# A change to a kernel

A Trainium2 kernel in raw Bass. Each change is traced through the code before it is run; then its result is given, and at the end why.

## The inputs

The reference program's inputs, by name, type and shape:

~~~text
x: float32 [32, 56, 512]
ctx_4096: float32 [32, 1500, 512]
L0_xattn_Wq: float32 [512, 512]
L0_xattn_bq: float32 [512]
L0_xattn_Wk: float32 [512, 512]
L0_xattn_bk: float32 [512]
L0_ffn_sign: float32 [512, 512]
L0_ffn_scale: float32 []
~~~

## The kernel

This version passes the check below. Lines that stand in the diff are not repeated here, as marked.

~~~python
from contextlib import ExitStack
import concourse.bass as bass
from concourse import mybir
F32 = mybir.dt.float32
F32R = mybir.dt.float32r
ALU = mybir.AluOpType
ACT = mybir.ActivationFunctionType
AX_X = mybir.AxisListType.X
HALF = 64
QUAD = 32
QUADS = 4
GROUPS = 3
AHEAD = 10
LOW = -1e30
def xattn_ffn_kernel(nc, x, ctx_in, Wq, bq, Wk, bk, sign, scale, out):
    B, T, D = x.shape
    S = ctx_in.shape[1]
    STEPS = B // 2
    C = D // 128
    J = D // QUAD
    KT_N = 12
    Q = S // KT_N
    KPG = KT_N // GROUPS
    GK = KPG * Q
    R = HALF + T
    SCALE = float(D) ** -0.5
    EPS = 1e-5
    MAIN = Q // 16 * 16
    REST = Q - (QUADS - 1) * QUAD
    GAPS = QUAD - REST
    assert Q * KT_N == S and 96 < Q < 128 and T <= HALF and STEPS % 2 == 0 and 6 <= AHEAD <= J
    x_v = x.rearrange("(n b) t d -> n b t d", b=2)
    out_v = out.rearrange("(n b) t d -> n b t d", b=2)
    ctx_rows = ctx_in.rearrange("b s d -> (b s) d")
    with ExitStack() as stack:
        def sb(name, shape):
            return stack.enter_context(nc.sbuf_tensor(name, shape, F32))
        def sb_r(name, shape):
            return stack.enter_context(nc.sbuf_tensor(name, shape, F32R))
        def pb(name, shape):
            return stack.enter_context(nc.psum_tensor(name, shape, F32))
        def sem(name):
            return stack.enter_context(nc.semaphore(name))
        keys = [sb(f"keys{i}", [128, 2, KT_N, D]) for i in range(2)]
# ... lines 45 to 67 stand in the diff
        eps = sb("eps", [128, 1])
        x_norm = sb("x_norm", [128, D])
        x_res = sb("x_res", [128, D])
        xn = sb("xn", [128, D])
        xnT = sb("xnT", [128, C, 2, T])
        crow = [sb(f"crow{i}", [128, 1]) for i in range(2)]
        qT = sb("qT", [128, QUADS, C, 2, T])
        gmax = sb("gmax", [128, QUADS])
        smax = sb("smax", [128, 1])
        cmax = sb("cmax", [128, 1])
        ebias = sb("ebias", [128, 1])
        gsum = sb("gsum", [128, GROUPS])
# ... lines 80 to 88 stand in the diff
        x1nT_high = sb_r("x1nT_high", [128, C, R])
        x1nT_low = sb_r("x1nT_low", [128, C, R])
        xstat = sb("xstat", [128, 6])
        xmv = sb("xmv", [128, 2])
        xvar = sb("xvar", [128, 1])
        xrstd = sb("xrstd", [128, 1])
        ystat = sb("ystat", [128, 6])
        ymv = sb("ymv", [128, 2])
        yvar = sb("yvar", [128, 1])
        yrstd = sb("yrstd", [128, 1])
        scores = pb("scores", [128, QUADS, 512])
        bank_a = pb("bank_a", [128, 512])
# ... lines 101 to 111 stand in the diff
        out_stored = sem("out_stored")
# ... lines 113 to 135 stand in the diff
        xmv_ready = sem("xmv_ready")
        xvar_ready = sem("xvar_ready")
        xrstd_ready = sem("xrstd_ready")
        xn_ready = sem("xn_ready")
        crow_ready = sem("crow_ready")
        xT_full = sem("xT_full")
# ... lines 142 to 147 stand in the diff
        cmax_ready = sem("cmax_ready")
        ebias_ready = sem("ebias_ready")
        exp_ready = sem("exp_ready")
        rsum_ready = sem("rsum_ready")
        rinv_ready = sem("rinv_ready")
        probsT_full = sem("probsT_full")
        probsT_copied = sem("probsT_copied")
        attended_group = sem("attended_group")
        x1_ready = sem("x1_ready")
        ystat_ready = sem("ystat_ready")
        ymv_ready = sem("ymv_ready")
        yvar_ready = sem("yvar_ready")
        yrstd_ready = sem("yrstd_ready")
        x1n_ready = sem("x1n_ready")
        yT_full = sem("yT_full")
        y_high_ready = sem("y_high_ready")
        y_low_ready = sem("y_low_ready")
        ffn_full = sem("ffn_full")
        result_ready = sem("result_ready")
        block = stack.enter_context(nc.Block())
        def over_steps(engine, step):
            step(0, 0, 0)
            with engine.Fori(0, STEPS // 2 - 2) as i:
                step(i * 2 + 1, 1, i)
                step(i * 2 + 2, 0, i + 1)
            step(STEPS - 3, 1, STEPS // 2 - 2)
            step(STEPS - 2, 0, STEPS // 2 - 1)
            step(STEPS - 1, 1, STEPS // 2 - 1)
        def is_first(p):
            return isinstance(p, int) and p == 0
        def is_last(p, back=0):
# ... lines 179 to 186 stand in the diff
                        src = ctx_rows[at:at + GK, :].rearrange("(q k) d -> q (k d)", k=KPG)
                        sp.dma_start(dst[0:MAIN], src[0:MAIN]).then_inc(keys_loaded[par], 16)
# ... lines 189 to 195 stand in the diff
                    sp.dma_start(dst[b * HALF:b * HALF + T, :], src[b]).then_inc(loaded, 16)
            def store(p):
# ... lines 198 to 220 stand in the diff
                    load_x(p, x_res, x_res_loaded)
                if not is_last(p, 1):
                    sp.wait_ge(xn_ready, p + 2)
                    load_x(p + 2, x_norm, x_norm_loaded)
                if not is_first(p):
                    sp.wait_ge(result_ready, p)
                    store(p - 1)
                if not is_last(p, 1):
                    for g in range(GROUPS):
                        sp.wait_ge(attended_group, p * GROUPS + g + 1)
                        load_keys(p + 2, par, g)
            over_steps(sp, step)
            sp.wait_ge(result_ready, STEPS)
            store(STEPS - 1)
            sp.wait_ge(out_stored, 32 * STEPS)
        @block.gpsimd
        def _(pool):
            nc.gpsimd.memset(ones[:], 1.0).then_inc(consts_ready, 1)
            nc.gpsimd.memset(x_norm[:], 0.0).then_inc(x_zeroed, 1)
            nc.gpsimd.memset(x_res[:], 0.0).then_inc(x_zeroed, 1)
            nc.gpsimd.memset(ident[:], 0.0).then_inc(ident_zero, 1)
            nc.gpsimd.memset(minus_half[:], -0.5).then_inc(consts_ready, 1)
            nc.gpsimd.memset(eps[:], EPS).then_inc(consts_ready, 1)
            pool.wait_ge(ident_zero, 1)
            nc.gpsimd.affine_select(out=ident[:], in_=ident[:], compare_op=ALU.not_equal, fill=1.0, base=0,
                                    pattern=[[-1, 128]], channel_multiplier=1).then_inc(consts_ready, 1)
            pool.wait_ge(consts_ready, 3)
            def x_rstd(p):
                pool.wait_ge(xmv_ready, p + 1)
                nc.gpsimd.tensor_tensor(xvar[0:R, :], xmv[0:R, 1:2], eps[0:R, :], ALU.add).then_inc(xvar_ready, 1)
                pool.wait_ge(xvar_ready, p + 1)
                nc.gpsimd.tensor_tensor(xrstd[0:R, :], xvar[0:R, :], minus_half[0:R, :],
                                        ALU.pow).then_inc(xrstd_ready, 1)
            def y_rstd(p):
                pool.wait_ge(ymv_ready, p + 1)
                nc.gpsimd.tensor_tensor(yvar[0:R, :], ymv[0:R, 1:2], eps[0:R, :], ALU.add).then_inc(yvar_ready, 1)
                pool.wait_ge(yvar_ready, p + 1)
                nc.gpsimd.tensor_tensor(yrstd[0:R, :], yvar[0:R, :], minus_half[0:R, :],
                                        ALU.pow).then_inc(yrstd_ready, 1)
            x_rstd(0)
            x_rstd(1)
            def step(p, par, half):
                if not is_first(p):
                    y_rstd(p - 1)
                if not is_last(p, 1):
                    x_rstd(p + 2)
            over_steps(pool, step)
            y_rstd(STEPS - 1)
        @block.scalar
        def _(act):
            def copy(out_ap, in_ap):
                return nc.scalar.activation(out_ap, in_ap, ACT.Copy)
            def x_copy(p):
# ... lines 274 to 279 stand in the diff
                    f = (i + 2) % QUADS
                    copy(qT[QUAD * i:QUAD * (i + 2), 2, :, :, :],
                         qT[QUAD * f:QUAD * (f + 2), 0, :, :, :]).then_inc(q_spread_act, 1)
            def q_spread_odd(p):
                for s in (1, 3):
                    for i in range(QUADS):
                        f = (i + s) % QUADS
                        copy(qT[QUAD * i:QUAD * (i + 1), s, :, :, :],
                             qT[QUAD * f:QUAD * (f + 1), 0, :, :, :]).then_inc(q_spread_act, 1)
            def exps(p):
                act.wait_ge(ebias_ready, p + 1)
                for g in range(GROUPS):
                    nc.scalar.activation(
                        probs[0:R, KPG * g:KPG * (g + 1), :].rearrange("r k (i c) -> r i k c", c=QUAD),
                        scores[0:R, :, KPG * QUAD * g:KPG * QUAD * (g + 1)].rearrange("r i (k c) -> r i k c", c=QUAD),
                        ACT.Exp, bias=ebias[0:R, :], scale=1.0, accum_out=gsum[0:R, g:g + 1]).then_inc(exp_ready, 1)
            def probs_copy(p, g):
                bank = (bank_b[:, :], scores[:, 0, :], scores[:, 1, :])[g]
                act.wait_ge(probsT_full, p * GROUPS + g + 1)
                copy(probsT[0:Q, KPG * g:KPG * (g + 1), :],
                     bank[0:Q, 0:KPG * R].rearrange("q (k r) -> q k r", r=R)).then_inc(probsT_copied, 1)
            def y_high(p):
# ... lines 302 to 319 stand in the diff
                if not is_first(p):
                    y_high(p - 1)
                exps(p)
                if not is_last(p):
                    q_spread_two(p + 1)
                for g in range(GROUPS):
                    probs_copy(p, g)
                if not is_last(p):
                    q_spread_odd(p + 1)
            over_steps(act, step)
            y_high(STEPS - 1)
        @block.vector
        def _(dve):
            def turn(p, par, half, j):
                if not is_first(p):
                    dve.wait_ge(turned_used, (p - 1) * J + (j + 1))
                nc.vector.transpose(
                    turned[:, j, :, :, :].rearrange("p b k c -> p (b k) c"),
                    keys[par][:, :, :, QUAD * j:QUAD * (j + 1)].rearrange("p b k c -> p (b k) c")
# ... lines 339 to 347 stand in the diff
            def x_aggregate(p):
                nc.vector.bn_aggr(xmv[0:R, :], xstat[0:R, :]).then_inc(xmv_ready, 1)
            def x_normalise(p):
                dve.wait_ge(xrstd_ready, p + 1)
                if not is_first(p):
# ... lines 353 to 358 stand in the diff
                    dve.wait_ge(probsT_full, (p - 1) * GROUPS)
                nc.vector.tensor_tensor_reduce(out=cprod[0:R, :], in0=xn[0:R, :], in1=crep[0:R, :], scale=1.0,
                                               scalar=cconst[0:R, :], op0=ALU.mult, op1=ALU.add,
                                               accum_out=crow[par][0:R, :]).then_inc(crow_ready, 1)
            def q_add(p):
                dve.wait_ge(q_full, p + 1)
                nc.vector.tensor_tensor(qT[:, 0, :, :, :].rearrange("p c b t -> p c (b t)"),
                                        bank_c[:, 0:C * 2 * T].rearrange("p (c n) -> p c n", c=C),
                                        qbias[:, :].rearrange("p (c o) -> p c o", o=1).to_broadcast([128, C, 2 * T]),
                                        ALU.add).then_inc(q_copied, 1)
            def softmax_bias(p, par):
                dve.wait_ge(turned_used, p * J + J)
                nc.vector.reduce_max(gmax[0:R, :], scores[0:R, :, 0:KT_N * QUAD], AX_X).then_inc(gmax_ready, 1)
                dve.wait_ge(gmax_ready, p + 1)
                nc.vector.reduce_max(smax[0:R, :], gmax[0:R, :], AX_X).then_inc(smax_ready, 1)
                dve.wait_ge(smax_ready, p + 1)
                dve.wait_ge(crow_ready, p + 1)
                nc.vector.tensor_tensor(cmax[0:R, :], smax[0:R, :], crow[par][0:R, :], ALU.add).then_inc(cmax_ready, 1)
                dve.wait_ge(cmax_ready, p + 1)
                nc.vector.tensor_tensor(ebias[0:R, :], crow[par][0:R, :], cmax[0:R, :],
                                        ALU.subtract).then_inc(ebias_ready, 1)
            def row_sums(p):
                dve.wait_ge(exp_ready, (p + 1) * GROUPS)
                nc.vector.reduce_sum(rsum[0:R, :], gsum[0:R, :], AX_X).then_inc(rsum_ready, 1)
                dve.wait_ge(rsum_ready, p + 1)
                nc.vector.reciprocal(rinv[0:R, :], rsum[0:R, :]).then_inc(rinv_ready, 1)
            def residual(p):
                dve.wait_ge(attended_group, p * GROUPS + GROUPS)
                dve.wait_ge(rinv_ready, p + 1)
                dve.wait_ge(x_res_loaded, p * 32 + 32)
                nc.vector.scalar_tensor_tensor(out=x1[0:R, :], in0=attended[0:R, :], scalar=rinv[0:R, :],
                                               in1=x_res[0:R, :], op0=ALU.mult, op1=ALU.add).then_inc(x1_ready, 1)
            def x1_stats(p):
                dve.wait_ge(x1_ready, p + 1)
                nc.vector.bn_stats(ystat[0:R, :], x1[0:R, :]).then_inc(ystat_ready, 1)
            def x1_aggregate(p):
                nc.vector.bn_aggr(ymv[0:R, :], ystat[0:R, :]).then_inc(ymv_ready, 1)
            def x1_normalise(p):
                dve.wait_ge(yrstd_ready, p + 1)
                if not is_first(p):
                    dve.wait_ge(yT_full, p)
                    dve.wait_ge(out_stored, p * 32)
                nc.vector.tensor_scalar(x1n[0:R, :], x1[0:R, :], ymv[0:R, 0:1], yrstd[0:R, :],
                                        ALU.subtract, ALU.mult).then_inc(x1n_ready, 1)
            def y_low(p):
                dve.wait_ge(y_high_ready, p + 1)
                nc.vector.tensor_tensor(x1nT_low[:, :, :], bank_b[:, 0:C * R].rearrange("p (c r) -> p c r", c=C),
                                        x1nT_high[:, :, :].bitcast(F32), ALU.subtract).then_inc(y_low_ready, 1)
            def finish(p):
                dve.wait_ge(ffn_full, p + 1)
# ... lines 409 to 478 stand in the diff
                if not first:
                    finish(p - 1)
                row_sums(p)
                nxt = (p + 1, 1 - par, half + par)
                if not last:
                    turns(*nxt, (0, 1, 2, 3))
                if not is_last(p, 1):
                    x_stats(p + 2)
                    dve.wait_ge(xstat_ready, p + 3)
                if not last:
                    turns(*nxt, (4,))
                if not is_last(p, 1):
                    x_aggregate(p + 2)
                if not last:
                    turns(*nxt, (5, 6))
                if not is_last(p, 1):
                    x_normalise(p + 2)
                if not last:
                    turns(*nxt, (7,))
                if not is_last(p, 1):
                    c_column(p + 2, par)
                if not last:
                    turns(*nxt, range(8, AHEAD))
            over_steps(dve, step)
            p = STEPS - 1
            residual(p)
            x1_stats(p)
            dve.wait_ge(ystat_ready, p + 1)
            x1_aggregate(p)
            x1_normalise(p)
            y_low(p)
            finish(p)
        @block.tensor
        def _(pe):
            def transpose_x(p):
                pe.wait_ge(xn_ready, p + 1)
                for c in range(C):
                    mm = pe.transpose(bank_a[:, c * 128:c * 128 + R], xn[0:R, c * 128:(c + 1) * 128], ident[0:R, 0:R])
                mm.then_inc(xT_full, 1)
            def transpose_y(p):
                pe.wait_ge(x1n_ready, p + 1)
                for c in range(C):
                    mm = pe.transpose(bank_b[:, c * R:(c + 1) * R], x1n[0:R, c * 128:(c + 1) * 128], ident[0:R, 0:R])
                mm.then_inc(yT_full, 1)
# ... lines 523 to 531 stand in the diff
                    bank = (bank_b[:, :], scores[:, 0, :], scores[:, 1, :])[g]
                    pe.wait_ge(exp_ready, p * GROUPS + (1 if g == 0 else GROUPS))
                    for k in range(KPG):
# ... lines 535 to 541 stand in the diff
                    if g == GROUPS - 1 and not is_first(p):
                        pe.wait_ge(result_ready, p)
                    for k in range(KPG * g, KPG * (g + 1)):
                        for b in range(2):
                            mm = pe.matmul(attended[b * HALF:b * HALF + T, :], probsT[0:Q, k, b * HALF:b * HALF + T],
# ... lines 547 to 556 stand in the diff
                        rows = slice(QUAD * i, QUAD * (i + 1))
                        columns = scores[:, i, 0:KT_N * QUAD].rearrange("p (k c) -> p k c", c=QUAD)
                        for b in range(2):
                            mm = pe.matmul(columns[b * HALF:b * HALF + T, :, 0:n],
                                           qT[rows, (j - i) % QUADS, j // QUADS, b, :],
                                           turned[rows, j, b, :, 0:n], start=(j == 0), stop=(j == J - 1))
                    mm.then_inc(turned_used, 1)
            def feed_forward(p):
                pe.wait_ge(y_high_ready, p + 1)
                if is_first(p):
                    pe.wait_ge(signs_split, 1)
                for c in range(C):
                    pe.matmul(bank_a[0:R, :], x1nT_high[:, c, :], signs_high[:, c, :], start=(c == 0), stop=False)
                    pe.matmul(bank_a[0:R, :], x1nT_high[:, c, :], signs_low[:, c, :], start=False, stop=False)
                pe.wait_ge(y_low_ready, p + 1)
                for c in range(C):
                    mm = pe.matmul(bank_a[0:R, :], x1nT_low[:, c, :], signs_high[:, c, :], start=False,
                                   stop=(c == C - 1))
                mm.then_inc(ffn_full, 1)
            def keep_warm(bank, times):
# ... lines 577 to 609 stand in the diff
                score(p)
                if not last:
                    transpose_x(p + 1)
                if not first:
                    transpose_y(p - 1)
                if not last:
                    queries(p + 1)
                if not first:
                    feed_forward(p - 1)
                transpose_probs(p)
                attend(p, par)
            over_steps(pe, step)
            p = STEPS - 1
            keep_warm(scores[:, 0, :], 13)
            transpose_y(p)
            feed_forward(p)
_INS = ["x", "ctx_4096", "L0_xattn_Wq", "L0_xattn_bq", "L0_xattn_Wk", "L0_xattn_bk", "L0_ffn_sign", "L0_ffn_scale"]
def kernel(**inputs):
    import numpy as _np
    import concourse.bacc as _bacc
    from concourse import mybir as _mybir
    from concourse.bass_utils import run_bass_kernel_spmd as _run
    nc = _bacc.Bacc("TRN2", target_bir_lowering=False, num_devices=1)
    arrays, args = {}, []
    for name in _INS:
        a = _np.ascontiguousarray(inputs[name])
        if a.ndim == 0:
            a = a.reshape(1)
        arrays[f"in_{name}"] = a
        args.append(nc.dram_tensor(f"in_{name}", a.shape, _mybir.dt.from_np(a.dtype), kind="ExternalInput").ap())
    args.append(nc.dram_tensor("out_0", inputs["x"].shape, _mybir.dt.from_np(_np.dtype("float32")),
                               kind="ExternalOutput").ap())
    xattn_ffn_kernel(nc, *args)
    r = _run(nc, [arrays], core_ids=[0])
    return r.results[0]["out_0"]
~~~

## The check

Each version is built for the chip and then run in the instruction-level simulator with its race detector on. The run must end, and the outputs must be finite and agree with the reference within bounds. A version can fail by a data race, a semaphore race, a deadlock, NaN or inf, wrong values, a read of memory that it has not written, or a refusal by the build. The simulator fills memory that was never written with NaN and refuses most reads of bytes that still belong to an earlier tile.

## Change 1, to the kernel above

~~~diff
--- before.py
+++ after.py
@@ -45,23 +45,25 @@
         turned = sb("turned", [128, J, 2, KT_N, QUAD])
         wk = keys[1][:, 0, 0:C, :]
         wq = keys[1][:, 1, 0:C, :]
-        signs = keys[1][:, 0, KPG:KPG + C, :]
+        signs = keys[1][:, 1, KT_N - C:KT_N, :]
         wqk = sb("wqk", [128, C, D])
         qbias = sb("qbias", [128, C])
         crep = sb("crep", [128, D])
         cconst = sb("cconst", [128, 1])
-        bqc = sb("bqc", [128, C])
-        bkc = sb("bkc", [128, C])
+        smalls = sb("smalls", [128, 2 * C + 1])
+        bqc = smalls[:, 0:C]
+        bkc = smalls[:, C:2 * C]
+        gain = smalls[:, 2 * C:2 * C + 1]
         bprod = sb("bprod", [128, C])
         bsum = sb("bsum", [128, 1])
         signs_high = sb_r("signs_high", [128, C, D])
         signs_low = sb_r("signs_low", [128, C, D])
         gain_in = sb("gain_in", [1, 1])
-        gain = sb("gain", [128, 1])
         gabs = sb("gabs", [128, 1])
         gexp = sb("gexp", [128, 1])
         glog = sb("glog", [128, 1])
         softplus = sb("softplus", [128, 1])
+        unused = sb("unused", [128, 1])
         ones = sb("ones", [128, 128])
         ident = sb("ident", [128, 128])
         minus_half = sb("minus_half", [128, 1])
@@ -80,9 +82,12 @@
         rsum = sb("rsum", [128, 1])
         rinv = sb("rinv", [128, 1])
         probs = sb("probs", [128, KT_N, 128])
-        bkrep = probs[:, 0:C, :]
         cprod = probs[:, 0:D // 128, :].rearrange("p k c -> p (k c)")
         probsT = sb("probsT", [128, KT_N, R])
+        acc_k = probs[:, C:2 * C, :].rearrange("p k c -> p (k c)")
+        acc_q = probs[:, 2 * C:3 * C, :].rearrange("p k c -> p (k c)")
+        b_rows = (probsT[0:1, 0:6, :].rearrange("p k r -> p (k r)")[:, 0:D],
+                  probsT[0:1, 6:12, :].rearrange("p k r -> p (k r)")[:, 0:D])
         x1 = sb("x1", [128, D])
         x1n = sb("x1n", [128, D])
         result = x1n
@@ -101,11 +106,10 @@
         bank_b = pb("bank_b", [128, 512])
         bank_c = pb("bank_c", [128, 512])
         attended = pb("attended", [128, 512])
-        wk_loaded = sem("wk_loaded")
-        wq_loaded = sem("wq_loaded")
+        w_loaded = [sem(f"w_loaded{i}") for i in range(2)]
         b_loaded = sem("b_loaded")
         sign_loaded = sem("sign_loaded")
-        gain_loaded = sem("gain_loaded")
+        first_loaded = [sem(f"first_loaded{g}") for g in range(GROUPS)]
         keys_loaded = [sem(f"keys_loaded{i}") for i in range(2)]
         x_norm_loaded = sem("x_norm_loaded")
         x_res_loaded = sem("x_res_loaded")
@@ -113,23 +117,26 @@
         consts_ready = sem("consts_ready")
         ident_zero = sem("ident_zero")
         x_zeroed = sem("x_zeroed")
+        smalls_full = sem("smalls_full")
+        smalls_copied = sem("smalls_copied")
         bprod_ready = sem("bprod_ready")
         bsum_ready = sem("bsum_ready")
-        brep_ready = sem("brep_ready")
-        setup_small = sem("setup_small")
-        smalls_copied = sem("smalls_copied")
+        acc_k_ready = sem("acc_k_ready")
+        acc_q_ready = sem("acc_q_ready")
         setup_mm = sem("setup_mm")
-        wqk_act = sem("wqk_act")
-        wqk_dve = sem("wqk_dve")
-        psum_zeroed = sem("psum_zeroed")
+        wqk_copied = sem("wqk_copied")
+        qbias_full = sem("qbias_full")
+        qbias_ready = sem("qbias_ready")
+        crep_full = sem("crep_full")
+        crep_ready = sem("crep_ready")
         psum_set = sem("psum_set")
-        gain_copied = sem("gain_copied")
         gabs_ready = sem("gabs_ready")
         gexp_ready = sem("gexp_ready")
         glog_ready = sem("glog_ready")
         softplus_ready = sem("softplus_ready")
         signs_high_ready = sem("signs_high_ready")
         signs_split = sem("signs_split")
+        turned_parts = sem("turned_parts")
         turned_ready = sem("turned_ready")
         turned_used = sem("turned_used")
         xstat_ready = sem("xstat_ready")
@@ -142,6 +149,9 @@
         xT_copied = sem("xT_copied")
         q_full = sem("q_full")
         q_copied = sem("q_copied")
+        q_half_full = sem("q_half_full")
+        q_half_copied = sem("q_half_copied")
+        q_half_spread = sem("q_half_spread")
         q_spread_act = sem("q_spread_act")
         gmax_ready = sem("gmax_ready")
         smax_ready = sem("smax_ready")
@@ -179,8 +189,8 @@
             return isinstance(p, int) and p >= STEPS - 1 - back
         @block.sync
         def _(sp):
-            def load_keys(p, par, g):
-                for b in range(2):
+            def load_keys(p, par, g, bs=(0, 1), loaded=None):
+                for b in bs:
                     dst = keys[par][:, b, KPG * g:KPG * (g + 1), :].rearrange("q k d -> q (k d)")
                     at = p * (2 * S) + (b * S + g * GK)
                     if is_last(p) and b == 1 and g == GROUPS - 1:
@@ -189,7 +199,7 @@
                         sp.dma_start(dst[MAIN:Q], src[MAIN:Q]).then_inc(keys_loaded[par], 16)
                     else:
                         src = ctx_rows[bass.ds(at, 128 * KPG), :].rearrange("(q k) d -> q (k d)", k=KPG)
-                        sp.dma_start(dst, src).then_inc(keys_loaded[par], 16)
+                        sp.dma_start(dst, src).then_inc(loaded or keys_loaded[par], 16)
             def load_x(p, dst, loaded):
                 src = x_v[bass.ds(p, 1)].rearrange("n b t d -> (n b) t d")
                 for b in range(2):
@@ -198,23 +208,26 @@
                 dst = out_v[bass.ds(p, 1)].rearrange("n b t d -> (n b) t d")
                 for b in range(2):
                     sp.dma_start(dst[b], result[b * HALF:b * HALF + T, :]).then_inc(out_stored, 16)
-            sp.dma_start(wk, Wk.rearrange("(p c) x -> p c x", c=C)).then_inc(wk_loaded, 16)
-            sp.dma_start(bqc[:], bq.rearrange("(p c) -> p c", c=C)).then_inc(b_loaded, 16)
-            sp.dma_start(bkc[:], bk.rearrange("(p c) -> p c", c=C)).then_inc(b_loaded, 16)
-            sp.dma_start(wq, Wq.rearrange("(p c) x -> p c x", c=C)).then_inc(wq_loaded, 16)
-            sp.dma_start(gain_in[:], scale.rearrange("(a b) -> a b", a=1)).then_inc(gain_loaded, 16)
+            for i in range(2):
+                part = slice(i * C // 2, (i + 1) * C // 2)
+                sp.dma_start(wk[:, part, :], Wk.rearrange("(p c) x -> p c x", c=C)[:, part, :]).then_inc(w_loaded[i], 16)
+                sp.dma_start(wq[:, part, :], Wq.rearrange("(p c) x -> p c x", c=C)[:, part, :]).then_inc(w_loaded[i], 16)
             sp.wait_ge(x_zeroed, 2)
             load_x(0, x_norm, x_norm_loaded)
+            for g in range(GROUPS):
+                load_keys(0, 0, g, loaded=first_loaded[g])
             load_x(0, x_res, x_res_loaded)
-            for g in range(GROUPS):
-                load_keys(0, 0, g)
             sp.dma_start(signs, sign.rearrange("(c p) o -> p c o", p=128)).then_inc(sign_loaded, 16)
             sp.wait_ge(xn_ready, 1)
             load_x(1, x_norm, x_norm_loaded)
             sp.wait_ge(setup_mm, C)
+            sp.wait_ge(acc_k_ready, C)
+            sp.wait_ge(acc_q_ready, C)
+            load_keys(1, 1, 0)
+            load_keys(1, 1, 1)
+            load_keys(1, 1, 2, bs=(0,))
             sp.wait_ge(signs_split, 1)
-            for g in range(GROUPS):
-                load_keys(1, 1, g)
+            load_keys(1, 1, 2, bs=(1,))
             def step(p, par, half):
                 if not is_first(p):
                     sp.wait_ge(x1_ready, p)
@@ -274,6 +287,17 @@
                 act.wait_ge(xT_full, p + 1)
                 copy(xnT[:, :, :, :], bank_a[:, :].rearrange("p (c b h) -> p c b h", c=C, b=2)[
                     :, :, :, 0:T]).then_inc(xT_copied, 1)
+            def q_spread_half(half, spread):
+                cs = slice(half * C // 2, (half + 1) * C // 2)
+                for i in (0, 2):
+                    f = (i + 2) % QUADS
+                    copy(qT[QUAD * i:QUAD * (i + 2), 2, cs, :, :],
+                         qT[QUAD * f:QUAD * (f + 2), 0, cs, :, :]).then_inc(spread, 1)
+                for s in (1, 3):
+                    for i in range(QUADS):
+                        f = (i + s) % QUADS
+                        copy(qT[QUAD * i:QUAD * (i + 1), s, cs, :, :],
+                             qT[QUAD * f:QUAD * (f + 1), 0, cs, :, :]).then_inc(spread, 1)
             def q_spread_two(p):
                 act.wait_ge(q_copied, p + 1)
                 for i in (0, 2):
@@ -302,18 +326,24 @@
                 act.wait_ge(yT_full, p + 1)
                 copy(x1nT_high[:, :, :],
                      bank_b[:, 0:C * R].rearrange("p (c r) -> p c r", c=C)).then_inc(y_high_ready, 1)
+            for n, b in ((0, bq), (1, bk)):
+                act.dma_start(b_rows[n], b.rearrange("(a x) -> a x", a=1)).then_inc(b_loaded, 16)
+            act.dma_start(gain_in[:], scale.rearrange("(a b) -> a b", a=1)).then_inc(b_loaded, 16)
             act.wait_ge(gabs_ready, 1)
             nc.scalar.activation(gexp[:], gabs[:], ACT.Exp, scale=-1.0).then_inc(gexp_ready, 1)
             act.wait_ge(gexp_ready, 1)
             nc.scalar.activation(glog[:], gexp[:], ACT.Ln, bias=1.0).then_inc(glog_ready, 1)
-            for xc in (0, 2):
+            nc.scalar.activation(unused[:], gabs[:], ACT.Exp, scale=-1.0)
+            x_copy(0)
+            for xc in range(C):
                 act.wait_ge(setup_mm, xc + 1)
-                nc.scalar.activation(wqk[:, xc, :], scores[:, xc, :], ACT.Copy, scale=SCALE).then_inc(wqk_act, 1)
-            x_copy(0)
+                nc.scalar.activation(wqk[:, xc, :], scores[:, xc, :], ACT.Copy, scale=SCALE).then_inc(wqk_copied, 1)
+            act.wait_ge(q_half_copied, 1)
+            q_spread_half(0, q_half_spread)
+            act.wait_ge(q_copied, 1)
+            q_spread_half(1, q_spread_act)
             act.wait_ge(sign_loaded, 16)
             copy(signs_high[:, :, :], signs).then_inc(signs_high_ready, 1)
-            q_spread_two(0)
-            q_spread_odd(0)
             def step(p, par, half):
                 if not is_last(p):
                     x_copy(p + 1)
@@ -339,9 +369,14 @@
                 ).then_inc(turned_ready, 1)
             def turns(p, par, half, js):
                 if js[0] == 0:
-                    dve.wait_ge(keys_loaded[par], half * 96 + 96 + (16 if is_last(p) else 0))
+                    dve.wait_ge(keys_loaded[par], half * 96 + par * 96 + (16 if is_last(p) else 0))
                 for j in js:
                     turn(p, par, half, j)
+            def turn_third(g, j, done):
+                ks = slice(KPG * g, KPG * (g + 1))
+                for b in range(2):
+                    mm = nc.vector.transpose(turned[:, j, b, ks, :], keys[0][:, b, ks, QUAD * j:QUAD * (j + 1)])
+                mm.then_inc(done, 1)
             def x_stats(p):
                 dve.wait_ge(x_norm_loaded, p * 32 + 32)
                 nc.vector.bn_stats(xstat[0:R, :], x_norm[0:R, :]).then_inc(xstat_ready, 1)
@@ -353,6 +388,13 @@
                     dve.wait_ge(xT_full, p)
                 nc.vector.tensor_scalar(xn[0:R, :], x_norm[0:R, :], xmv[0:R, 0:1], xrstd[0:R, :],
                                         ALU.subtract, ALU.mult).then_inc(xn_ready, 1)
+            def add_bias(half, copied):
+                cs = slice(half * C // 2, (half + 1) * C // 2)
+                nc.vector.tensor_tensor(
+                    qT[:, 0, cs, :, :].rearrange("p c b t -> p c (b t)"),
+                    (bank_c, attended)[half][:, 0:C * 2 * T].rearrange("p (c n) -> p c n", c=C)[:, cs, :],
+                    qbias[:, cs].rearrange("p (c o) -> p c o", o=1).to_broadcast([128, C // 2, 2 * T]),
+                    ALU.add).then_inc(copied, 1)
             def c_column(p, par, early=False):
                 dve.wait_ge(xn_ready, p + 1)
                 if not early:
@@ -409,70 +451,88 @@
                 dve.wait_ge(yT_full, p + 1)
                 nc.vector.scalar_tensor_tensor(out=result[0:R, :], in0=bank_a[0:R, :], scalar=softplus[0:R, :],
                                                in1=x1[0:R, :], op0=ALU.mult, op1=ALU.add).then_inc(result_ready, 1)
-            dve.wait_ge(b_loaded, 32)
-            nc.vector.tensor_tensor(bprod[:], bqc[:], bkc[:], ALU.mult).then_inc(bprod_ready, 1)
-            dve.wait_ge(consts_ready, 4)
-            for dc in range(C):
-                nc.vector.tensor_scalar(bkrep[:, dc, :], ones[:], bkc[:, dc:dc + 1], None,
-                                        ALU.mult).then_inc(brep_ready, 1)
-            dve.wait_ge(bprod_ready, 1)
-            nc.vector.reduce_sum(bsum[:], bprod[:], AX_X).then_inc(bsum_ready, 1)
-            x_stats(0)
-            dve.wait_ge(xstat_ready, 1)
-            x_aggregate(0)
+            dve.wait_ge(smalls_full, 1)
+            nc.vector.tensor_copy(smalls[:], bank_b[:, 0:2 * C + 1]).then_inc(smalls_copied, 1)
+            dve.wait_ge(smalls_copied, 1)
+            nc.vector.scalar_tensor_tensor(out=gabs[:], in0=gain, scalar=-1.0, in1=gain,
+                                           op0=ALU.mult, op1=ALU.max).then_inc(gabs_ready, 1)
+            nc.vector.tensor_tensor(bprod[:], bqc, bkc, ALU.mult).then_inc(bprod_ready, 1)
+            def accumulate(acc, w, b, c, ready):
+                if c == 0:
+                    nc.vector.tensor_scalar(acc, w[:, c, :], b[:, c:c + 1], None, ALU.mult).then_inc(ready, 1)
+                else:
+                    dve.wait_ge(ready, c)
+                    nc.vector.scalar_tensor_tensor(out=acc, in0=w[:, c, :], scalar=b[:, c:c + 1], in1=acc,
+                                                   op0=ALU.mult, op1=ALU.add).then_inc(ready, 1)
+            for i in range(2):
+                dve.wait_ge(w_loaded[i], 32)
+                for c in range(i * C // 2, (i + 1) * C // 2):
+                    accumulate(acc_k, wk, bqc, c, acc_k_ready)
+                    accumulate(acc_q, wq, bkc, c, acc_q_ready)
+                if i == 0:
+                    dve.wait_ge(bprod_ready, 1)
+                    nc.vector.reduce_sum(bsum[:], bprod[:], AX_X).then_inc(bsum_ready, 1)
+                    x_stats(0)
+                    dve.wait_ge(xstat_ready, 1)
+                    x_aggregate(0)
             x_normalise(0)
-            dve.wait_ge(setup_small, 1)
-            nc.vector.tensor_scalar(qbias[:], attended[:, 2:2 + C], SCALE, None, ALU.mult).then_inc(smalls_copied, 1)
-            nc.vector.tensor_scalar(crep[:], bank_c[:, :], SCALE, None, ALU.mult).then_inc(smalls_copied, 1)
-            nc.vector.tensor_scalar(cconst[:], attended[:, 0:1], SCALE, None, ALU.mult).then_inc(smalls_copied, 1)
-            nc.vector.tensor_copy(gain[:], attended[:, 1:2]).then_inc(gain_copied, 1)
-            dve.wait_ge(gain_copied, 1)
-            nc.vector.scalar_tensor_tensor(out=gabs[:], in0=gain[:], scalar=-1.0, in1=gain[:],
-                                           op0=ALU.mult, op1=ALU.max).then_inc(gabs_ready, 1)
-            dve.wait_ge(smalls_copied, 3)
-            c_column(0, 0, True)
-            nc.vector.memset(attended[:, :], 0.0).then_inc(psum_zeroed, 1)
-            for xc in (1, 3):
-                dve.wait_ge(setup_mm, xc + 1)
-                nc.vector.tensor_scalar(wqk[:, xc, :], scores[:, xc, :], SCALE, None, ALU.mult).then_inc(wqk_dve, 1)
             dve.wait_ge(glog_ready, 1)
-            nc.vector.scalar_tensor_tensor(out=softplus[:], in0=gain[:], scalar=0.0, in1=glog[:],
+            nc.vector.scalar_tensor_tensor(out=softplus[:], in0=gain, scalar=0.0, in1=glog[:],
                                            op0=ALU.max, op1=ALU.add).then_inc(softplus_ready, 1)
-            dve.wait_ge(wqk_act, 2)
-            dve.wait_ge(wqk_dve, 2)
-            nc.vector.memset(scores[:, :, :], 0.0).then_inc(psum_zeroed, 1)
-            dve.wait_ge(psum_zeroed, 2)
+            dve.wait_ge(first_loaded[0], 32)
+            for j in range(J):
+                turn_third(0, j, turned_parts)
+            dve.wait_ge(qbias_full, 1)
+            nc.vector.tensor_scalar(qbias[:], bank_b[:, 16:16 + C], SCALE, None, ALU.mult).then_inc(qbias_ready, 1)
+            nc.vector.tensor_scalar(cconst[:], bank_b[:, 16 + C:17 + C], SCALE, None, ALU.mult).then_inc(qbias_ready, 1)
+            dve.wait_ge(wqk_copied, C)
             nc.vector.memset(
                 scores[:, QUADS - 1, 0:KT_N * QUAD].rearrange("p (k c) -> p k c", c=QUAD)[:, :, REST:QUAD],
                 LOW).then_inc(psum_set, 1)
+            dve.wait_ge(first_loaded[1], 32)
+            for j in range(J):
+                if j in (6, 11):
+                    dve.wait_ge(qbias_ready, 2)
+                if j == 6:
+                    dve.wait_ge(q_half_full, 1)
+                    add_bias(0, q_half_copied)
+                if j == 11:
+                    dve.wait_ge(q_full, 1)
+                    add_bias(1, q_copied)
+                turn_third(1, j, turned_parts)
+            dve.wait_ge(first_loaded[2], 32)
+            for j in range(J):
+                turn_third(2, j, turned_ready)
+            dve.wait_ge(crep_full, 1)
+            nc.vector.tensor_scalar(crep[:], attended[:, :], SCALE, None, ALU.mult).then_inc(crep_ready, 1)
             x_stats(1)
             dve.wait_ge(xstat_ready, 2)
             x_aggregate(1)
-            q_add(0)
+            dve.wait_ge(crep_ready, 1)
+            c_column(0, 0, True)
             x_normalise(1)
             c_column(1, 1, True)
-            dve.wait_ge(signs_high_ready, 1)
-            nc.vector.tensor_tensor(signs_low[:, :, :], signs, signs_high[:, :, :].bitcast(F32),
-                                    ALU.subtract).then_inc(signs_split, 1)
-            dve.wait_ge(softplus_ready, 1)
-            turns(0, 0, 0, range(0, AHEAD))
+            def split_signs():
+                dve.wait_ge(softplus_ready, 1)
+                dve.wait_ge(signs_high_ready, 1)
+                nc.vector.tensor_tensor(signs_low[:, :, :], signs, signs_high[:, :, :].bitcast(F32),
+                                        ALU.subtract).then_inc(signs_split, 1)
             def step(p, par, half):
                 first, last = is_first(p), is_last(p)
                 if not first:
                     residual(p - 1)
-                turns(p, par, half, (AHEAD,))
-                if not first:
+                    turns(p, par, half, (AHEAD,))
                     x1_stats(p - 1)
                     dve.wait_ge(ystat_ready, p)
-                turns(p, par, half, (AHEAD + 1,))
-                if not first:
+                    turns(p, par, half, (AHEAD + 1,))
                     x1_aggregate(p - 1)
-                turns(p, par, half, (AHEAD + 2, AHEAD + 3))
-                if not first:
+                    turns(p, par, half, (AHEAD + 2, AHEAD + 3))
                     x1_normalise(p - 1)
-                turns(p, par, half, range(AHEAD + 4, J))
+                    turns(p, par, half, range(AHEAD + 4, J))
                 softmax_bias(p, par)
-                if not first:
+                if first:
+                    split_signs()
+                else:
                     y_low(p - 1)
                 if not last:
                     q_add(p + 1)
@@ -523,9 +583,12 @@
             def queries(p):
                 pe.wait_ge(xT_copied, p + 1)
                 for yc in range(C):
+                    bank = attended if is_first(p) and yc >= C // 2 else bank_c
                     for xc in range(C):
-                        mm = pe.matmul(bank_c[:, yc * 2 * T:(yc + 1) * 2 * T], wqk[:, xc, yc * 128:(yc + 1) * 128],
+                        mm = pe.matmul(bank[:, yc * 2 * T:(yc + 1) * 2 * T], wqk[:, xc, yc * 128:(yc + 1) * 128],
                                        xnT[:, xc, :, :], start=(xc == 0), stop=(xc == C - 1))
+                    if is_first(p) and yc == C // 2 - 1:
+                        mm.then_inc(q_half_full, 1)
                 mm.then_inc(q_full, 1)
             def transpose_probs(p):
                 for g in range(GROUPS):
@@ -535,7 +598,9 @@
                         mm = pe.transpose(bank[0:Q, k * R:(k + 1) * R], probs[0:R, KPG * g + k, 0:Q], ident[0:R, 0:R])
                     mm.then_inc(probsT_full, 1)
             def attend(p, par):
-                if not is_first(p):
+                if is_first(p):
+                    pe.wait_ge(crep_ready, 1)
+                else:
                     pe.wait_ge(x1_ready, p)
                 for g in range(GROUPS):
                     pe.wait_ge(probsT_copied, p * GROUPS + g + 1)
@@ -547,10 +612,16 @@
                                            keys[par][0:Q, b, k, :], start=(k == 0), stop=(k == KT_N - 1))
                     mm.then_inc(attended_group, 1)
             def score(p):
-                pe.wait_ge(q_spread_act, p * 10 + 10)
+                if is_first(p):
+                    pe.wait_ge(q_half_spread, 10)
+                    pe.wait_ge(turned_parts, 2 * J)
+                else:
+                    pe.wait_ge(q_spread_act, p * 10 + 10)
                 if not is_first(p):
                     pe.wait_ge(exp_ready, p * GROUPS)
                 for j in range(J):
+                    if is_first(p) and j == J // 2:
+                        pe.wait_ge(q_spread_act, 10)
                     pe.wait_ge(turned_ready, p * J + j + 1)
                     for i in range(QUADS):
                         n = REST if i == QUADS - 1 else QUAD
@@ -577,33 +648,39 @@
                 for _ in range(times):
                     pe.matmul(bank[:, 0:128], ones[:, :], ones[:, :], start=True, stop=True)
             pe.wait_ge(consts_ready, 1)
-            keep_warm(bank_a, 12)
-            pe.wait_ge(b_loaded, 32)
-            pe.wait_ge(brep_ready, C)
-            pe.wait_ge(wk_loaded, 16)
-            for yc in range(C):
-                for dc in range(C):
-                    pe.matmul(attended[:, 2 + yc:3 + yc], wk[:, dc, yc * 128:(yc + 1) * 128], bqc[:, dc:dc + 1],
-                              start=(dc == 0), stop=(dc == C - 1))
-            pe.wait_ge(wq_loaded, 16)
+            keep_warm(bank_a, 8)
+            pe.wait_ge(b_loaded, 48)
+            for n in range(2):
+                for c in range(C):
+                    pe.matmul(bank_b[:, n * C + c:n * C + c + 1],
+                              b_rows[n].rearrange("a (p c) -> a c p", c=C)[:, c, :], ones[0:1, 0:1],
+                              start=True, stop=True)
+            pe.matmul(bank_b[:, 2 * C:2 * C + 1], ones[0:1, :], gain_in[:, :], start=True,
+                      stop=True).then_inc(smalls_full, 1)
+            keep_warm(bank_a, 4)
             for dc in range(C):
-                pe.matmul(bank_c[:, :], bkrep[:, dc, :], wq[:, dc, :], start=(dc == 0), stop=(dc == C - 1))
-            pe.wait_ge(consts_ready, 4)
-            pe.wait_ge(bsum_ready, 1)
-            pe.matmul(attended[:, 0:1], ones[:, :], bsum[:, :], start=True, stop=True)
-            pe.wait_ge(gain_loaded, 16)
-            pe.matmul(attended[:, 1:2], ones[0:1, :], gain_in[:, :], start=True, stop=True).then_inc(setup_small, 1)
-            for xc in range(C):
-                for dc in range(C):
+                if dc == C - 1:
+                    transpose_x(0)
+                if dc % (C // 2) == 0:
+                    pe.wait_ge(w_loaded[dc // (C // 2)], 32)
+                for xc in range(C):
                     mm = pe.matmul(scores[:, xc, :], wq[:, dc, xc * 128:(xc + 1) * 128], wk[:, dc, :],
                                    start=(dc == 0), stop=(dc == C - 1))
-                mm.then_inc(setup_mm, 1)
-            transpose_x(0)
-            pe.wait_ge(wqk_act, 2)
-            pe.wait_ge(wqk_dve, 2)
-            pe.wait_ge(smalls_copied, 3)
+                    if dc == C - 1:
+                        mm.then_inc(setup_mm, 1)
+            pe.wait_ge(smalls_copied, 1)
+            pe.wait_ge(acc_k_ready, C)
+            for yc in range(C):
+                pe.matmul(bank_b[:, 16 + yc:17 + yc], acc_k[:, yc * 128:(yc + 1) * 128], ones[:, 0:1],
+                          start=True, stop=True)
+            pe.wait_ge(bsum_ready, 1)
+            pe.matmul(bank_b[:, 16 + C:17 + C], ones[:, :], bsum[:, :], start=True, stop=True).then_inc(qbias_full, 1)
+            pe.wait_ge(wqk_copied, C)
             queries(0)
-            pe.wait_ge(psum_zeroed, 2)
+            pe.wait_ge(acc_q_ready, C)
+            pe.wait_ge(q_copied, 1)
+            pe.matmul(attended[:, :], ones[:, :], acc_q, start=True, stop=True).then_inc(crep_full, 1)
+            keep_warm(scores[:, 0, :], 5)
             pe.wait_ge(psum_set, 1)
             def step(p, par, half):
                 first, last = is_first(p), is_last(p)
~~~

### Trace

1. Hunks in order, with D = 512, C = 4, J = 16 and KPG = 4 (one bank per 512 columns fixes D).
   - Tensors: `signs` moves to `keys[1][:, 1, 8:12, :]`; `bqc`, `bkc`, `gain` become slices of `smalls` (9 columns); `unused` is added.
   - Aliases: `acc_k` = probs 4:8, `acc_q` = probs 8:12, `b_rows` = row 0 of probsT; `bkrep` goes.
   - Semaphores: `w_loaded`, `first_loaded`, `turned_parts`, `q_half_*`, `acc_*`, `crep_*`, `qbias_*` in; `psum_zeroed`, `setup_small` and others out.
   - SP: split weight loads, first keys on `first_loaded`, `load_keys(1, 1, ...)` in parts.
   - ACT: bias DMAs, all four `wqk` copies, half spreads.
   - DVE: accumulations, `turn_third`, `add_bias`, late `split_signs`, no `turns` in step 0.
   - PE: new setup order, `queries(0)` over two banks, new waits in `score` and `attend`, and no `consts_ready` 4 wait.

2. Space. The old `bqc`, `bkc`, `gain` take 16+16+4 = 36 bytes and `smalls` takes 36; `unused` adds 4. With each tensor padded to 32 bytes it is 96 before and 64+32 = 96 after. For T = 64 the large tensors sum to 147456 (keys, turned) + 8192 + 2048 + 16384 + 1024 + 6144 + 2048 + 8192 + 6144 + 6144 + 4096 + 4096 = 211968. The small ones add about 250 unpadded, against about 212,800. Padding could bring this close to the limit, yet the padded sum is the same before and after.

3. Small vectors. ACT sends three DMAs on `b_loaded`, and PE waits for 48, the full count. `b_rows[n]` as "a (p c) -> a c p" gives b[pC+c] as a [1,128] stationary operand, so column n*C+c holds the old `bqc`/`bkc` layout. removed DVE reads bank_b after `smalls_full`, and PE writes bank_b 16: only after `smalls_copied`. No two engines meet there.

4. Accumulations. For c = 0 a `tensor_scalar` writes; for c = 1..3 `dve.wait_ge(ready, c)` precedes the in-place add. The sum over c, then over p by a ones column, equals the old `wk` × `bqc` contraction; `crep` likewise from `acc_q`. `w_loaded[i]` at 32 covers two DMAs each. Does `cprod` (probs 0:4) touch these? The ranges are disjoint. `exps(0)` overwrites probs only after `ebias_ready`, which follows `turned_used` 16, behind PE's `acc_q` matmul.

5. PE setup. At dc = 3, `transpose_x(0)` waits `xn_ready` 1. DVE reaches `x_normalise(0)` after both weight halves and waits only on Pool there, so no cycle exists. bank_a is separate from the four open score banks. `setup_mm` rises once per xc at dc = 3, and ACT copies bank xc while PE writes xc+1.

6. Is `ident` still ordered before the transpose? PE now waits only `consts_ready` 1. The chain is xn_ready ← xrstd_ready ← a Pool `tensor_tensor` issued after `affine_select`. The Trainium skill (GPSIMD reference) says a Pool instruction completes when all eight cores are done, and each core takes instruction N+1 after its share of N. Completion of the later one therefore implies completion of the earlier. It holds, though indirectly.

7. The zeroing is gone: are rows T..63 of `scores` and `attended` ever unwritten? The setup matmuls write all 128 partitions × 512 columns of each score bank, and the crep matmul writes all of `attended`. `keep_warm(scores[:, 0, :], 5)` leaves 128.0 in columns 0:128, so smax is 128 and exp stays ≤ 1. Those rows are finite and are never stored. The valid rows start with `start=(j == 0)`. The LOW memset on bank 3 waits `wqk_copied` 4 and PE waits `psum_set`; meanwhile PE's warm matmuls sit in bank 0.

8. Queries(0). yc 0,1 go to bank_c with `q_half_full`, yc 2,3 to attended with `q_full`. DVE `add_bias(0)` reads bank_c while PE writes attended: different banks. `add_bias(1)` reads yc 2,3 in attended after `q_full`. PE waits `q_copied` 1 before crep overwrites attended. DVE reaches j = 11 needing qbias_full, wqk_copied and first_loaded[1], all of which precede PE's wait. `attend(0)` then waits `crep_ready`.

9. Spreads. Each half gives 2+8 = 10 increments. Score j = 0..7 uses c = 0,1 after `q_half_spread` 10; j = 8 waits `q_spread_act` 10. Step 1 waits 20: 10 + 10. `q_copied` is 1 after setup and 2 after `q_add(1)`, matching `q_spread_two(1)`.

10. `turn_third` increments only on the second transpose (b = 1). Is the first one covered? The skill's PSUM page calls the VectorE queue strict FIFO, and its VectorE page says the next op does not start until the pipe empties. That covers completion order. `turned_parts` ends at 32 = 2·J; `turned_ready` rises 16 in the third pass. Step 1's turns wait `turned_used` j+1, as counted before. The shape is [128, 4, 32] on both sides.

11. Keys. `load_keys(1, 1, 0)` overwrites wk/wq after `setup_mm` 4 and both acc counts of 4. Third 2 of b = 0 misses `signs`; b = 1 waits `signs_split`. Six DMAs give 96. The wait is half·96 + par·96: p = 1 → 96, p = 2 (par 0, half 1) → 96, p = 3 → 192, last → 96·STEPS/2 + 16. Since first_loaded took step 0, these agree.

12. `signs_low` is read by `feed_forward(0)`, called with a loop expression, so `if is_first(p)` emits no wait there. Is the read covered? DVE issues `split_signs` before `q_add(1)`; `score(1)` waits `q_spread_act` 20, behind `q_copied` 2. `turned_ready` for step 1 is later still on DVE, so the FIFO order covers it.

13. Deadlock around `signs_split`: DVE needs `turned_used` 16, softplus, and `signs_high_ready`, which ACT gives before its step 0. SP then loads the last piece, and DVE's `turns(1)` wait at 96 follows. `c_column(0)` waits `crep_ready`, and `cconst` was waited at j = 6. All progress.

14. Weighing: no failing place was found. The riskiest access is PE's read of `ident`, closed by `pe.wait_ge(xn_ready, p + 1)` through Pool's completion order; `signs_low` and the b = 0 transposes rest on the same kind of argument. The forecast is a pass, with a data race on these as the remaining doubt.

Verdict before the run: it passes the check (chance of passing: 80 in 100).

### Result

The version failed with a data race.

~~~text
RaceCondition: Single-core race (core 0)
WRITE(xn) without proper synchronization with prior op READ(xn) which is DVE instruction #121, but this WRITE is only synchronized with DVE instructions through #120.
Prior Instruction I-752 : DVE TENSOR_TENSOR_REDUCE wait:S[xn_ready]>=1 out=[dt.float32@probs_set:[[1536, 120], [1, 512]], dt.float32@crow0_set:[[1, 120], [1, 1]]] in=[dt.float32@xn_set:[[512, 120], [1, 512]], dt.float32@crep_set:[[512, 120], [1, 512]], dt.float32@cconst_set:[[1, 120], [1, 1]], 1] isa_opcode=174 verify=True op_name=TENSOR_TENSOR_REDUCE rd1_en=True subdim=0 shape=CustomDveShape.TTSS imm2=0.0 row=1 perf_max=0 stateful=False 
Current Instruction I-755 : DVE TensorScalarPtr wait:S[xT_full]>=1 out=[dt.float32@xn_set:[[512, 120], [1, 512]]] in=[dt.float32@x_norm_set:[[512, 120], [1, 512]], dt.float32@xmv_set:[[2, 120], [1, 1]], dt.float32@xrstd_set:[[1, 120], [1, 1]]] op0=AluOpType.subtract reverse0=False op1=AluOpType.mult reverse1=False apply_transpose=False is_tensor_scalar_addr=False is_scalar_tensor_tensor=False is_tensor_tensor_scan=False negate_second_output=False  update:S[xn_ready]++1
~~~

## Trying a fix

The message sets a WRITE of `xn`, I-755, against an earlier READ, I-752, DVE instruction #121. I-752 writes `crow0`, so it is `c_column(0, 0, True)`; I-755 is `x_normalise(1)`. DVE knows its own completions only through #120, `x_aggregate(1)`: `xrstd_ready` 2 follows Pool's wait on `xmv_ready` 2, which that instruction gives before #121. `xT_full` 1 covers only PE's read. In the old setup, waits on later DVE work, such as `psum_zeroed` 2, stood between the two calls. The change deleted them and put the calls side by side. The repair must supply completion of the reduce before the overwrite. Its own `crow_ready` reaches 1 then, so the wait belongs between the calls. In step 0, `x_normalise(2)` is covered, since `x_aggregate(2)` comes after `c_column(1, 1, True)`.

~~~diff
--- before.py
+++ after.py
@@ -511,4 +511,5 @@
             dve.wait_ge(crep_ready, 1)
             c_column(0, 0, True)
+            dve.wait_ge(crow_ready, 1)
             x_normalise(1)
             c_column(1, 1, True)
~~~

`crow_ready` rises to 1 only when instruction #121 completes, so `x_normalise(1)` can no longer overwrite `xn` early. The increment is already issued and depends on nothing behind the new wait, so no cycle arises, and no count or space total changes. The remaining risk is a second race that this one hid, in the rearranged setup or the left-out lines; the other printed overwrites on DVE are each covered by a wait. Chance of passing: 86 in 100.

The patched version passed the check.

The pass confirms that ordering the reduce before `x_normalise(1)` closes the reported race, and that run reported no other; the patched version was not run on a chip. The patch cures the fault that the check reported. Putting `c_column(0, 0, True)` before `x_aggregate(1)` should also serve, untested. "The change deleted them" is too wide: `dve.wait_ge(xstat_ready, 2)` stayed, and the reduce moved behind it.

## Why change 1 failed

The rule comes from the message: for the check, queue order alone does not order a DVE write after an earlier DVE read, so a wait or an explicit drain must stand between them, and a wait must lead back to the reader or to a later DVE instruction. In the passing kernel `c_column(0, 0, True)` also stood before `x_aggregate(1)`, so the `xrstd_ready` wait itself covered the read.

Harm on a chip is unclear. The PSUM page calls the queue strict FIFO, and the stale data measured on the VectorE page is for a read after a write.

The trace in hindsight. Step 13 went past the place. It read `c_column(0)` only for its operands ("waits `crep_ready`", "`cconst` was waited at j = 6") and never asked who next overwrites `xn`. Listing the waits of `x_normalise(1)` and tracing each to its DVE source would have shown that none follows the reduce. The removed `psum_zeroed` wait, which step 7 took only as loss of zeroing, was also never checked for the DVE instructions it ordered.

Step 10 used FIFO and the pipe drain as completion order, and step 12 leaned on FIFO again. The VectorE page says the drain is no data-visibility fence and that an instruction not held starts earlier. Those places differ from the fault, though: there a later DVE instruction's increment is awaited. The message's "through #120" suggests the checker counts that as covering earlier ones. The patched version keeps both places and passes, which settles nothing about the chip.

Step 7 put `smax` at 128 for the rows that no score matmul writes. In step 0 `reduce_max` reads columns 0:384 of all four banks, and outside the warm-up columns and the LOW gaps those rows hold setup products, so `smax` is only at least 128 there. The bound of 1 on the exponentials stands.

Step 2 took T = 64 for its total; the message's 120 rows give T = 56.

Step 1's "no `turns` in step 0" holds only for the keys of step 0: the `turns(*nxt, ...)` calls for step 1 remain there. Step 14 placed its doubt on `ident`, `signs_low` and the b = 0 transposes, none of which is the reported access.

To carry over. When setup instructions in raw Bass are reordered or a same-engine wait is removed, trace the waits of each DVE overwrite, and those before it in the queue, back to their DVE sources. If the last DVE reader of the buffer comes earlier in the queue, at least one source must be that reader or a DVE instruction after it, unless an explicit drain on DVE stands between the two.
